# A change to a kernel

A Trainium2 kernel in raw Bass. Each change is traced through the code before it is run; then its result is given, and at the end why.

## The inputs

The reference program's inputs, by name, type and shape:

~~~text
x: float32 [4, 256, 256]
ctx_512: float32 [4, 256, 64]
mask_SxS2_bk1: bool [256, 256]
mask_BxS2_bf0: bool [4, 256]
L0_attn_wq: float32 [256, 2048]
L0_attn_wk: float32 [256, 512]
L0_attn_wv: float32 [256, 512]
L0_attn_wo: float32 [2048, 256]
L0_xattn_Wq: float32 [64, 64]
L0_xattn_bq: float32 [64]
L0_xattn_Wk: float32 [64, 64]
L0_xattn_bk: float32 [64]
L0_ffn_weight: float32 [256, 256]
L0_ffn_scale: float32 [256]
L0_ffn_expert_masks: float32 [32, 256, 256]
L0_ffn_router_w: float32 [32, 256]
~~~

## The kernel

This version passes the check below. Parts that the changes do not touch are left out, as marked.

~~~python
import concourse.bass as bass
from concourse import mybir
from contextlib import ExitStack
B, S, H = 4, 256, 256
NH, NG, D = 16, 4, 128
HG = NH // NG
CHUNK, NCH, TOPK = 32, 8, 4
E_N = 32
CTX = 64
P = 128
KC = H // P
TT = S // P
NT = B * TT
STEPS = NG * 2
SEGS = NT + E_N - 1
SEG_ROWS = (SEGS + 1) // 4
ROW = 264
# ... lines 18 to 21 left out
NCAND = NCH - 1
USES = {0: ["K", "Q", "V0", "V1"], 1: ["Q"], 2: ["K", "Q"], 3: ["Q"],
        4: ["K", "Q"], 5: ["Q"], 6: ["K", "Q"], 7: ["Q"]}
USE0 = {l: sum(len(USES[m]) for m in range(l)) for l in range(9)}
ROPE0 = {l: sum(u in ("K", "Q") for m in range(l) for u in USES[m]) for l in range(9)}
N_USE, N_ROPE, PRE = USE0[8], ROPE0[8], 3
# ... lines 28 to 36 stand in the diff
        def sb(name, shape, dt=fp32):
            return ctx.enter_context(nc.sbuf_tensor(name, shape, dt))
        def pb(name, shape, dt=fp32):
# ... lines 40 to 51 stand in the diff
        xscore = sb("xscore", [P, NT, ROW])
        xnrow = sb("xnrow", [P, TT, H])
        xnT_hi = sb("xnT_hi", [P, KC, S], f32r)
        xnT_lo = sb("xnT_lo", [P, KC, S], f32r)
        qs = sb("qs", [P, 2, 2, 2, S])
        qt, swap = qs[:, 0], qs[:, 1]
        kt = sb("kt", [P, 2, S + NCH])
        values = sb("values", [P, TT, NG * D])
        pp = sb("pp", [P, 4, 384])
        probs, pT = pp[:, 0:2], pp[:, 2:4]
        oT_hi = sb("oT_hi", [P, 2, S], f32r)
        oT_lo = sb("oT_lo", [P, 2, S], f32r)
        tab_sb = sb("tab_sb", [P, 4, S])
        cos_sb, sin_sb, cosq_sb, sinq_sb = (tab_sb[:, i] for i in range(4))
        con_all = sb("con_all", [P, 256 + P])
        con, id_sb = con_all[:, 0:256], con_all[:, 256:256 + P]
        id_bf = sb("id_bf", [P, P], bf16)
        ct_bf = sb("ct_bf", [P, 3, P], bf16)
        cau_bf, tri_bf = ct_bf[:, 0], ct_bf[:, 1:3]
        post = sb("post", [P, TT, H])
        bias_x = sb("bias_x", [P, TT, H], bf16)
        smask_sb = sb("smask_sb", [P, TT, S], u8)
        kmask_sb = sb("kmask_sb", [P, B, S], u8)
        small = sb("small", [P, 512])
        xw_all = sb("xw_all", [CTX, 2 * CTX + 2])
        xw_sb = xw_all[:, 0:2 * CTX].rearrange("p (a n) -> p a n", a=2)
        xb_sb = xw_all[:, 2 * CTX:2 * CTX + 2]
        ffn_sb = sb("ffn_sb", [P, KC * H + KC * E_N])
# ... lines 80 to 99 stand in the diff
        iota_j = con[:, 104:104 + SEGS]
        bound = con[:, 144:151]
        tile_no = con[:, 152:159]
        eps2, neg_half2 = con[:, 176:178], con[:, 178:180]
        token = con[:, 160:168]
        nm = [small[:, 4 * i:4 * i + 4] for i in range(2)]
# ... lines 106 to 122 left out
        lnm, lsum = small[:, 200:202], small[:, 202:204]
# ... lines 124 to 126 left out
        ot = banks[:, 6]
        y_flat = banks[:, 7]
        y = y_flat.rearrange("p (t n) -> p t n", t=TT)
        sums_flat = banks[:, :, :].rearrange("p b n -> p (b n)")[:, 2 * 512 - H:2 * 512 + (NT - 1) * H]
        x0_loaded, cross_loaded, masks_loaded = sem("x0_loaded"), sem("cross_loaded"), sem("masks_loaded")
        weight_loaded = [sem(f"weight_loaded{i}") for i in range(len(SLICES))]
        w_hi_ready, w_lo_ready = sem("w_hi_ready"), sem("w_lo_ready")
        normed_rows_ready, xnT_in_bank, xnT_hi_ready, xnT_lo_ready = sem("normed_rows_ready"), sem("xnT_in_bank"), sem("xnT_hi_ready"), sem("xnT_lo_ready")
        proj_filled, proj_read_by_act, proj_read_by_dve = sem("proj_filled"), sem("proj_read_by_act"), sem("proj_read_by_dve")
        sin_part_ready, rotation_done, chunk_sums_ready = sem("sin_part_ready"), sem("rotation_done"), sem("chunk_sums_ready")
        recips_ready = sem("recips_ready")
        scores_ready, row_min_ready, exp_ready, probs_ready = sem("scores_ready"), sem("row_min_ready"), sem("exp_ready"), sem("probs_ready")
        probsT_in_bank, probsT_ready = sem("probsT_in_bank"), sem("probsT_ready")
        product_in_bank, oT_hi_ready, oT_lo_ready, output_added = sem("product_in_bank"), sem("oT_hi_ready"), sem("oT_lo_ready"), sem("output_added")
        dve_softmax, dve_ternary, dve_norm, dve_post = sem("dve_softmax"), sem("dve_ternary"), sem("dve_norm"), sem("dve_post")
        x1_ready, x1_normed, x2_ready, cross_scored = sem("x1_ready"), sem("x1_normed"), sem("x2_ready"), sem("cross_scored")
        cross_max_ready, cross_exp_ready, x2_normed, x2T_in_bank = sem("cross_max_ready"), sem("cross_exp_ready"), sem("x2_normed"), sem("x2T_in_bank")
# ... lines 144 to 150 stand in the diff
        var_eps_ready, var_eps2_ready = sem("var_eps_ready"), sem("var_eps2_ready")
        stats_ready, rstd_ready, stats2_ready, rstd2_ready = sem("stats_ready"), sem("rstd_ready"), sem("stats2_ready"), sem("rstd2_ready")
# ... lines 153 to 159 stand in the diff
        def bank(l, name):
            return (PRE + USE0[l] + USES[l].index(name)) % 2
        def rope(b, l, name):
            return PRE + N_ROPE * b + ROPE0[l] + (0 if name == "K" or l % 2 else 1)
        def need(eng, s, n):
            if not isinstance(n, int) or n > 0:
# ... lines 166 to 171 left out
        def w(name, part):
            t = w_hi if part == 0 else w_lo
            return t[:, SLICES.index(name), :]
        PARTS = ((0, 0), (0, 1), (1, 0))
        def load_row(engine, table, r):
            return nc.values_load_multi_w_load_instructions(
                seg_i[0:1, table, bass.ds(4 * r, 4)], engines=[engine], min_val=0, max_val=((NT - 1) * H, E_N - 1, (NT - 1) * P)[table],
                skip_runtime_bounds_check_because="a tile is a count of at most NT - 1 edges, and an expert lies below E_N as the last edge does")[1]
        block = ctx.enter_context(nc.Block())
        def read_back(eng, m):
            eng.dma_start(xscore[:, 2 * m:2 * m + 2, :], scratch[2 * m * P:2 * (m + 1) * P].rearrange("(i p) n -> p i n", p=P)).then_inc(back[m], 16)
        @block.sync
        def _(sp):
# ... lines 185 to 188 left out
            def load_w(i):
                sp.dma_start(raw[SLICES[i]], wsrc[SLICES[i]]).then_inc(weight_loaded[i], 16)
            sp.dma_start(rows[:, 0:TT, 0:H], xr[:, 0:TT]).then_inc(x0_loaded, 16)
            load_w(0)
            load_w(1)
            sp.dma_start(tab_sb[:, :, :].rearrange("p a s -> p (a s)"), tables).then_inc(tables_loaded, 16)
            for i in range(2, len(SLICES)):
# ... lines 196 to 211 stand in the diff
        @block.gpsimd
        def _(pool):
            def inverse_std(mv_, rstd_, s_in, n, s_out, s_add):
                pool.wait_ge(s_in, n)
                nc.gpsimd.tensor_tensor(rstd_, mv_[:, :, 1], eps2, ALU.add).then_inc(s_add, 1)
                pool.wait_ge(s_add, n)
                nc.gpsimd.tensor_tensor(rstd_, rstd_, neg_half2, ALU.pow).then_inc(s_out, 1)
            def rotate(i, r, n_, width, dst):
                sw = swap[:, i % 2, 0:width, :]
                pool.wait_ge(proj_read_by_act, n_ + 1)
                nc.gpsimd.tensor_tensor(sw, sw, (sin_sb if width == 1 else sinq_sb)[:, :].unsqueeze(1).to_broadcast([P, width, S]), ALU.mult).then_inc(sin_part_ready, 1)
                pool.wait_ge(proj_read_by_dve, r + 1)
                pool.wait_ge(sin_part_ready, r + 1)
                nc.gpsimd.tensor_tensor(dst, dst, sw, ALU.add).then_inc(rotation_done, 1)
# ... lines 226 to 228 left out
            pool.dma_start(smask_sb[:, :, :], smask.rearrange("(t p) s -> p t s", p=P)).then_inc(key_masks_loaded, 16)
            pool.dma_start(kmask_sb[:, :, :].rearrange("p b s -> p (b s)"),
                           kmask.rearrange("b s -> (b s)").rearrange("(a n) -> a n", a=1).to_broadcast([P, B * S])).then_inc(key_masks_loaded, 16)
            pool.dma_start(ffn_sb[:, :], ffw).then_inc(ffn_loaded, 16)
            pool.dma_start(fs_sb[:, :], ffscale.rearrange("(a n) -> a n", a=1).to_broadcast([P, H])).then_inc(ffn_loaded, 16)
            pool.wait_ge(tables_loaded, 16)
# ... lines 235 to 243 stand in the diff
                                r = rope(b, l, name)
                                i = PRE + ROPE0[l] + (0 if name == "K" or l % 2 else 1)
                                n_ = use(b, l, name)
                                if name == "K":
                                    g = (l // 2 + 1) % NG
                                    rotate(i, r, n_, 1, kt[:, g % 2:g % 2 + 1, 0:S])
                                else:
                                    rotate(i, r, n_, 2, qt[:, l % 2])
                    if l == 0:
                        pool.wait_ge(masks_loaded, 32 * (b + 1))
# ... lines 254 to 260 stand in the diff
                        inverse_std(mv2, rstd2, stats2_ready, 2 * (b - 1) + (1 if l == 1 else 2), rstd2_ready, var_eps2_ready)
                    if not first and l == 2:
                        cross_scores(b - 1)
            def cross_scores(p):
                pool.wait_ge(x1_normed, p + 1)
                if isinstance(p, int) and p == 0:
                    pool.wait_ge(setup_by_act, 8)
                nc.gpsimd.tensor_tensor(post[:, :, :], post[:, :, :], xscore[:, bass.ds(TT * p, TT), 0:S], ALU.mult).then_inc(cross_scored, 1)
                pool.wait_ge(cross_scored, 2 * p + 1)
                pool.wait_ge(mask_bias_ready, 2 * p + 2)
                nc.gpsimd.tensor_tensor(post[:, :, :], post[:, :, :], bias_x[:, :, :], ALU.add).then_inc(cross_scored, 1)
# ... lines 272 to 275 left out
            nc.gpsimd.memset(bias_x[:, :, :], 0.0).then_inc(tl["zeros"], 1)
            for i in range(NT):
                if i == 0:
                    pool.wait_ge(tl["places"], 1)
                nc.gpsimd.indirect_dma_start(scratch, bass.IndirectOffsetOnAxis(slot_u[:, i:i + 1], 0),
                                             rows[:, i, :], None).then_inc(tl["scattered"], 16)
            pool.wait_ge(tl["tokens"], 1)
            for i in range(NT):
                pool.wait_ge(tl["finished"], i + 1)
                nc.gpsimd.indirect_dma_start(out, bass.IndirectOffsetOnAxis(tok_u[:, i:i + 1], 0),
                                             xscore[:, i, 0:H], None).then_inc(tl["written"], 16)
            pool.wait_ge(tl["written"], 16 * NT)
        @block.scalar
        def _(act):
            act.dma_start(con_all[:, :], consts).then_inc(consts_loaded, 16)
            act.dma_start(xw_all[:, :], xw).then_inc(cross_loaded, 16)
            act.dma_start(ctx_sb, ctxT).then_inc(cross_loaded, 16)
            def split_hi(i):
                act.wait_ge(weight_loaded[i], 16)
                nc.scalar.activation(w_hi[:, i, :], raw[SLICES[i]], ACT.Copy).then_inc(w_hi_ready, 1)
            def copy_ot(dst, s_):
                nc.scalar.activation(dst, ot[:, :], ACT.Copy).then_inc(s_, 1)
            def halves(i, r, n_, bk, width):
# ... lines 299 to 301 left out
                nc.scalar.activation(swap[0:64, i % 2, 0:width, :], src[64:128], ACT.Copy)
                nc.scalar.activation(swap[64:128, i % 2, 0:width, :], src[0:64], ACT.Copy).then_inc(proj_read_by_act, 1)
# ... lines 304 to 312 left out
            spare = [sc[:, 2, :], sc[:, 3, :], y[:, :, :].rearrange("p t n -> p (t n)"), ot[:, :]]
            for i in range(4):
                act.wait_ge(setup_by_pe, i + 1)
                nc.scalar.activation(xqk[:, i % 2, (i // 2) * 512:(i // 2 + 1) * 512], spare[i][0:CTX, :], ACT.Identity,
                                     bias=xb_sb[:, i % 2:i % 2 + 1]).then_inc(setup_by_act, 1)
            for i in range(NT // 2):
                act.wait_ge(setup_by_pe, 5 + i)
                nc.scalar.activation(xscore[:, 2 * i:2 * i + 2, 0:S], spare[i].rearrange("p (t n) -> p t n", t=2), ACT.Copy,
                                     scale=CTX ** -0.5).then_inc(setup_by_act, 1)
# ... lines 322 to 324 left out
            def body(b, first, last):
                for l in range(STEPS):
# ... lines 327 to 336 left out
                    if l == 5 and not last:
                        act.wait_ge(xnT_in_bank, b + 2)
                        nc.scalar.activation(xnT_hi[:, :, :].rearrange("p k s -> p (k s)"), proj[:, bank(6, "K"), :], ACT.Copy).then_inc(xnT_hi_ready, 1)
                    if not (first and l == 0):
# ... lines 341 to 343 left out
                        nc.scalar.activation(pT[:, :, :], sc[:, 2 * qq:2 * qq + 2, 0:384], ACT.Copy).then_inc(probsT_ready, 1)
# ... lines 345 to 347 left out
                    for h in range(2):
                        nc.scalar.activation(probs[:, h, 0:P], sc[:, 2 * q + h, 0:P], ACT.Exp, bias=nm[q][:, h:h + 1],
                                             scale=-1.0, accum_out=sums[q][:, h:h + 1])
                        last_i = nc.scalar.activation(probs[:, h, P:384], sc[:, 2 * q + h, P:384], ACT.Exp,
                                                      bias=nm[q][:, 2 + h:3 + h], scale=-1.0, accum_out=sums[q][:, 2 + h:3 + h])
# ... lines 353 to 357 left out
                    if not (first and l == 0) and not (last and l == 7):
                        product_hi()
                    act.wait_ge(recips_ready, v + 1)
                    for h in range(2):
                        nc.scalar.activation(probs[:, h, 0:P], probs[:, h, 0:P], ACT.Copy, scale=rsum[q][:, h:h + 1])
                        last_i = nc.scalar.activation(probs[:, h, P:384], probs[:, h, P:384], ACT.Copy, scale=rsum[q][:, 2 + h:3 + h])
# ... lines 364 to 366 left out
                    if first and l in LATE_HI:
                        split_hi(LATE_HI[l])
                    if l == 0:
                        for i, name in enumerate(("V0", "V1")):
                            act.wait_ge(proj_filled, use(b, 0, name) + 1)
                            nc.scalar.activation(values[:, i, :], proj[:, bank(0, name), :], ACT.Copy).then_inc(proj_read_by_act, 1)
                    if not first and l != 6 and not (last and l == 7):
                        post_act(b - 1, l)
            def post_act(p, l):
# ... lines 376 to 384 left out
                if l == 7:
                    act.wait_ge(expert_ready, p + 1)
                    for t in range(TT):
                        i = nc.scalar.activation(logit[:, t, :], logit[:, t, :], ACT.Exp, bias=lnm[:, t:t + 1],
                                                 accum_out=lsum[:, t:t + 1])
# ... lines 390 to 394 left out
            nc.scalar.activation(pT[:, :, :], sc[:, 2:4, 0:384], ACT.Copy).then_inc(probsT_ready, 1)
# ... lines 396 to 400 left out
                post_act(B - 1, l)
            act.wait_ge(tl["scattered"], 16 * NT)
            for m in range(1, NT // 2, 2):
                read_back(act, m)
            act.wait_ge(tl["expert_columns"], 1)
            nc.scalar.activation(expT[:, 0:4 * P], proj[:, 0], ACT.Copy)
# ... lines 407 to 414 stand in the diff
                return nc.vector.tensor_tensor(out_, a, b_, op)
            def carrier():
                dve.sem_inc(pace, 1)
            class Chain:
                def __init__(self, s, per):
                    self.s, self.per, self.base, self.n = s, per, 0, 0
# ... lines 421 to 432 left out
            def split_lo(i):
                dve.wait_ge(w_hi_ready, i + 1)
                nc.vector.tensor_tensor(w_lo[:, i, :], raw[SLICES[i]], w_hi[:, i, :].bitcast(fp32), ALU.subtract).then_inc(w_lo_ready, 1)
# ... lines 436 to 443 left out
            def row_apply(src, dst, mv_, rstd_, done):
                for t in range(TT):
                    i = nc.vector.tensor_scalar(dst[:, t, :], src[:, t, :], mv_[:, t, 0:1], rstd_[:, t:t + 1], ALU.subtract, ALU.mult)
# ... lines 447 to 449 left out
            def norm_stats(b):
# ... lines 451 to 455 left out
                row_stats(ln, rows[:, bass.ds(TT * b, TT), 0:H], bn, mv, stats_ready)
            def norm_apply(b):
                need(dve, xnT_in_bank, b)
                dve.wait_ge(rstd_ready, b + 1)
                row_apply(rows[:, bass.ds(TT * b, TT), 0:H], xnrow, mv, rstd, normed_rows_ready)
            def xt_lo(bank_):
                return nc.vector.tensor_tensor(xnT_lo[:, :, :].rearrange("p k s -> p (k s)"), bank_,
                                               xnT_hi[:, :, :].rearrange("p k s -> p (k s)").bitcast(fp32), ALU.subtract).then_inc(xnT_lo_ready, 1)
            def times_cos(n_, bk, width, dst):
                dve.wait_ge(proj_read_by_act, n_ + 1)
                tt(dst, proj[:, bk, 0:width * S].rearrange("p (h s) -> p h s", h=width),
                   (cos_sb if width == 1 else cosq_sb)[:, :].unsqueeze(1).to_broadcast([P, width, S]), ALU.mult).then_inc(proj_read_by_dve, 1)
            def chunk_sums(g, r):
                dve.wait_ge(rotation_done, r + 1)
                nc.vector.tensor_reduce(kt[:, g % 2, S:S + NCH], kt[:, g % 2, 0:S].rearrange("p (n c) -> p n c", c=CHUNK),
                                        AX.X, ALU.add).then_inc(chunk_sums_ready, 1)
# ... lines 472 to 481 left out
            xt_lo(ot[:, :])
# ... lines 483 to 493 left out
            def ternary():
                dve.wait_ge(ffn_loaded, 32)
                nc.vector.tensor_scalar(tern_flat, tern_flat, 2.0, 1.0, ALU.mult, ALU.min).then_inc(dve_ternary, 1)
                dve.wait_ge(dve_ternary, 1)
                nc.vector.tensor_scalar(tern_flat, tern_flat, -1.0, 12582912.0, ALU.max, ALU.add).then_inc(dve_ternary, 1)
# ... lines 499 to 505 stand in the diff
                q = l % 2
                s2 = sc[:, 2 * q:2 * q + 2, :]
                sm.at(v * SM_N)
                dve.wait_ge(scores_ready, v + 1)
                sm.count(tt(gate[:, :, 0:NCAND], cand.unsqueeze(1).to_broadcast([P, 2, NCAND]), s2[:, :, 384:384 + NCAND], ALU.subtract))
# ... lines 511 to 519 left out
                sm(nc.vector.scalar_tensor_tensor(selb[:, :, 0:NCAND], mark[:, :, 0:NCAND], PICKED, ncand.unsqueeze(1).to_broadcast([P, 2, NCAND]),
                                                  ALU.is_lt, ALU.mult), carry=True)
                for h in range(2):
                    view = s2[:, h, P:384].rearrange("p (n c) -> p n c", c=CHUNK)
                    i = nc.vector.tensor_tensor_reduce(out=view, in0=view, in1=selb[:, h].unsqueeze(2).to_broadcast([P, NCH, CHUNK]),
                                                       scale=1.0, scalar=3.0e38, op0=ALU.add, op1=ALU.min, accum_out=nm[q][:, 2 + h:3 + h])
# ... lines 526 to 529 left out
            def ot_lo(v1):
                dve.wait_ge(oT_hi_ready, v1 + 1)
                tt(oT_lo[:, :, :].rearrange("p k s -> p (k s)"), ot[:, :], oT_hi[:, :, :].rearrange("p k s -> p (k s)").bitcast(fp32),
                   ALU.subtract).then_inc(oT_lo_ready, 1)
            def body(b, first, last):
                for l in range(STEPS):
# ... lines 536 to 545 left out
                    if not first and l == 7:
# ... lines 547 to 552 left out
                    if not (first and l == 0):
# ... lines 554 to 556 left out
                    if first and l == 0:
                        ternary()
                    if first and l in LATE_LO:
                        split_lo(LATE_LO[l])
                    if l == 4 and not last:
                        norm_apply(b + 1)
                    if not first:
                        post_dve(b - 1, l)
                    if l == 3 and not last:
                        norm_stats(b + 1)
            POST_N = 7
# ... lines 568 to 573 stand in the diff
                nc.vector.tensor_copy(logit, ot[:, 0:TT * E_N].rearrange("p (t e) -> p t e", t=TT)).then_inc(logits_read, 1)
            def post_dve(p, l):
                base = p * POST_N
                r2 = rows[:, bass.ds(TT * p, TT), 0:H]
                if l == 1:
                    dve.wait_ge(output_added, STEPS * (p + 1))
                    tt(r2, r2, y[:, :, :], ALU.add).then_inc(x1_ready, 1)
# ... lines 581 to 583 left out
                if l == 0:
                    if isinstance(p, int) and p == 0 or not isinstance(p, int):
                        dve.wait_ge(key_masks_loaded, 32)
                    tt(bias_x[:, :, :], smask_sb[:, :, :], kmask_sb[:, bass.ds(p, 1), :].to_broadcast([P, TT, S]), ALU.max).then_inc(mask_bias_ready, 1)
                    dve.wait_ge(mask_bias_ready, 2 * p + 1)
                    nc.vector.tensor_scalar(bias_x[:, :, :], bias_x[:, :, :], NEG, None, ALU.mult).then_inc(mask_bias_ready, 1)
                if l == 2:
                    dve.wait_ge(rstd2_ready, 2 * p + 1)
                    row_apply(r2, post, mv2, rstd2, x1_normed)
                    if isinstance(p, int) and p == B - 1:
                        dve.wait_ge(x1_normed, B)
                        tt(post[:, :, :], post[:, :, :], xscore[:, TT * p:TT * (p + 1), 0:S], ALU.mult).then_inc(cross_scored, 1)
                        dve.wait_ge(cross_scored, 2 * p + 1)
                        for t in range(TT):
                            i = nc.vector.tensor_tensor_reduce(out=post[:, t, :], in0=post[:, t, :], in1=bias_x[:, t, :], scale=1.0,
                                                               scalar=2 * NEG, op0=ALU.add, op1=ALU.max, accum_out=xmx[:, t:t + 1])
                        i.then_inc(cross_scored, 1)
                if l == 3:
# ... lines 602 to 607 left out
                    nc.vector.tensor_scalar(xnm, xmx, -1.0, None, ALU.mult).then_inc(cross_max_ready, 1)
                if l == 4:
# ... lines 610 to 612 left out
                    pc(tt(xsum, xsum, xany, ALU.mult))
                    pc(nc.vector.reciprocal(xrs, xsum))
                    pc(tt(xrs, xrs, xany, ALU.mult))
                    for t in range(TT):
                        i = nc.vector.scalar_tensor_tensor(rows[:, bass.ds(TT * p + t, 1), 0:H].rearrange("p a n -> p (a n)"), post[:, t, :], xrs[:, t:t + 1],
                                                           rows[:, bass.ds(TT * p + t, 1), 0:H].rearrange("p a n -> p (a n)"), ALU.mult, ALU.add)
# ... lines 619 to 624 left out
                if l == 7:
# ... lines 626 to 633 left out
                    nc.vector.tensor_scalar(lnm, lg8x[:, :, 0], -1.0, None, ALU.mult)
                    dve.wait_ge(top_indexed, 2 * p + 2)
                    nc.vector.tensor_scalar(rows[:, bass.ds(TT * p, TT), 256:257].rearrange("p t a -> p (t a)"), idxx[:, :, 0],
                                            float(E_N - 1), None, ALU.min).then_inc(expert_ready, 1)
                    nc.vector.tensor_copy(rows[:, bass.ds(TT * p, TT), 259:260].rearrange("p t a -> p (t a)"), mv2[:, :, 0])
                    nc.vector.tensor_copy(rows[:, bass.ds(TT * p, TT), 260:261].rearrange("p t a -> p (t a)"), rstd2)
# ... lines 640 to 648 left out
            nc.vector.memset(seg_i[:, :, 0:1], 0).then_inc(tl["tables"], 1)
# ... lines 650 to 655 left out
            oh3 = oh.rearrange("p (e i) -> p i e", i=NT)
            tt(oh3, rows[:, :, 256].unsqueeze(2).to_broadcast([P, NT, E_N]), iota_e.unsqueeze(1).to_broadcast([P, NT, E_N]),
               ALU.is_equal).then_inc(tl["onehot"], 1)
# ... lines 659 to 663 left out
            run3 = run.rearrange("p (e i) -> p e i", e=E_N)
            tc(nc.vector.tensor_tensor_scan(run, cnt, zero256, 0.0, ALU.add, ALU.add))
            dve.wait_ge(tl["counts"], 2)
            wk1 = probs[:, 0, 0:256]
            tc(tt(wk1, proj[:, 0, 0:256], run, ALU.add))
            tc(tt(wk1, wk1, oh, ALU.mult))
            place = small[:, 0:NT]
            tc(nc.vector.tensor_reduce(place, wk1.rearrange("p (e i) -> p i e", i=NT), AX.X, ALU.add))
            nc.vector.tensor_copy(slot_u[:, :], place).then_inc(tl["places"], 1)
            q_c = swap[:, 0, 0, :].rearrange("p (i e) -> p i e", i=NT)
            incl = run3[:, :, NT - 1]
            tc(tt(q_c, incl.unsqueeze(1).to_broadcast([P, NT, E_N]), token.unsqueeze(2).to_broadcast([P, NT, E_N]), ALU.is_le))
            nc.vector.tensor_reduce(exp_q, q_c, AX.X, ALU.add).then_inc(tl["row_experts"], 1)
            edge_c = probs[:, 1, 0:7 * E_N].rearrange("p (i e) -> p i e", i=NT - 1)
            tc(tt(edge_c, incl.unsqueeze(1).to_broadcast([P, NT - 1, E_N]), bound.unsqueeze(2).to_broadcast([P, NT - 1, E_N]), ALU.is_lt))
            edge = small[:, 16:23]
            tc(nc.vector.tensor_reduce(edge, edge_c, AX.X, ALU.add))
            tc(tt(edge, edge, tile_no, ALU.add))
            seg_c = post[:, :, :].rearrange("p a b -> p (a b)")[:, 0:SEGS * (NT - 1)].rearrange("p (j i) -> p j i", i=NT - 1)
            tc(tt(seg_c, edge.unsqueeze(1).to_broadcast([P, SEGS, NT - 1]), iota_j.unsqueeze(2).to_broadcast([P, SEGS, NT - 1]), ALU.is_le))
            tile_f = small[:, 32:32 + SEGS]
            tc(nc.vector.tensor_reduce(tile_f, seg_c, AX.X, ALU.add))
            exp_f = small[:, 80:80 + SEGS]
            tc(tt(exp_f, iota_j, tile_f, ALU.subtract))
            nc.vector.tensor_scalar(seg_i[:, 0, 1:1 + SEGS], tile_f, float(H), None, ALU.mult)
            nc.vector.tensor_scalar(seg_i[:, 2, 1:1 + SEGS], tile_f, float(P), None, ALU.mult)
            nc.vector.tensor_copy(seg_i[:, 1, 1:1 + SEGS], exp_f).then_inc(tl["tables"], 1)
            def normalise(i):
                dve.wait_ge(back[i // 2], 16)
                if i > 3:
# ... lines 694 to 723 stand in the diff
                stage(r, False)
            stage(SEG_ROWS - 1, False, lambda k: finish(0, 0) if k == 0 else finish(1, 2) if k == 1 else None)
            finish(3, 4)
            finish(5, 6)
            finish(7, 7)
        @block.tensor
        def _(pe):
            mm = nc.tensor.matmul
            spare = [sc[:, 2, :], sc[:, 3, :], y[:, :, :].rearrange("p t n -> p (t n)"), ot[:, :]]
            def transposes(src, bank_):
                for t in range(TT):
                    for kc in range(KC):
                        i = nc.tensor.transpose(bank_[:, kc * S + t * P:kc * S + (t + 1) * P], src[:, t, kc * P:(kc + 1) * P], id_sb[:, :])
# ... lines 737 to 739 left out
            transposes(xnrow, ot).then_inc(xnT_in_bank, 1)
            def cross_attention():
                pe.wait_ge(cross_loaded, 32)
                for i in (0, 1, 2, 3):
                    if i == 3:
                        pe.wait_ge(xnT_lo_ready, 1)
                    mm(spare[i][0:CTX, :], xw_sb[:, i % 2, :], ctx_sb[:, (i // 2) * 512:(i // 2 + 1) * 512],
                       start=True, stop=True).then_inc(setup_by_pe, 1)
                for i in range(NT):
# ... lines 749 to 751 left out
                    xs = mm(spare[i // 2][:, (i % 2) * S:(i % 2 + 1) * S], xqk[:, 0, bb * S + t * P:bb * S + (t + 1) * P],
                            xqk[:, 1, bb * S:(bb + 1) * S], start=True, stop=True)
                    if i % 2:
                        xs.then_inc(setup_by_pe, 1)
# ... lines 756 to 762 left out
            def project(name, b, l, n_, bk, g):
                need(pe, proj_read_by_act, n_ - 1)
                need(pe, proj_read_by_dve, dve_seen(n_, b, l, name))
                if name == "K":
                    for n, (a, c) in enumerate(PARTS):
                        for kc in range(KC):
                            i = mm(proj[:, bk, 0:S], w("K", a)[:, kc * 512 + g * D:kc * 512 + (g + 1) * D],
                                   (xnT_hi if c == 0 else xnT_lo)[:, kc, :], start=(n + kc == 0), stop=(n == 2 and kc == KC - 1))
                elif name == "Q":
                    for h in range(2):
                        hh = 2 * (l % 2) + h
                        for n, (a, c) in enumerate(PARTS):
                            for kc in range(KC):
                                i = mm(proj[:, bk, h * S:(h + 1) * S], w(f"Q{g}", a)[:, kc * 512 + hh * D:kc * 512 + (hh + 1) * D],
                                       (xnT_hi if c == 0 else xnT_lo)[:, kc, :], start=(n + kc == 0), stop=(n == 2 and kc == KC - 1))
                else:
                    t = int(name[1])
                    for n, (a, c) in enumerate(PARTS):
                        for kc in range(KC):
                            i = mm(proj[:, bk, :], (xnT_hi if c == 0 else xnT_lo)[:, kc, t * P:(t + 1) * P],
                                   w("V", a)[:, kc * 512:(kc + 1) * 512], start=(n + kc == 0), stop=(n == 2 and kc == KC - 1))
                i.then_inc(proj_filled, 1)
            def scores(v, l):
                q, g = l % 2, l // 2
                need(pe, probsT_ready, v - 1)
                for h in range(2):
                    bk = sc[:, 2 * q + h, :]
                    mm(bk[:, 0:P], qt[:, q, h, 0:P], kt[:, g % 2, 0:P], start=True, stop=False)
                    mm(bk[:, 0:P], id_bf[:, :], cau_bf[:, :], start=False, stop=True)
                    mm(bk[:, P:P + S + NCH], qt[:, q, h, P:S], kt[:, g % 2, :], start=True, stop=False)
# ... lines 793 to 818 left out
            pe.wait_ge(w_lo_ready, 1)
            pe.wait_ge(xnT_lo_ready, 1)
            project("K", 0, 0, 0, 0, 0)
            pe.wait_ge(w_lo_ready, 2)
# ... lines 823 to 825 left out
            def body(b, first, last):
                for l in range(STEPS):
                    v = b * STEPS + l
                    def projections():
                        if last and l >= 6:
                            return
                        for name in USES[l]:
# ... lines 833 to 835 left out
                            if first:
                                pe.wait_ge(w_lo_ready, SLICES.index(f"Q{g}") + 1)
# ... lines 838 to 857 left out
                    if not first and l == 7:
# ... lines 859 to 864 left out
                    if not (first and l == 0) and not (last and l == 7):
                        transpose_probs(v - 1, (l - 1) % 2)
                    if not (first and l < 2):
                        if first and l % 2 == 0:
                            pe.wait_ge(w_lo_ready, SLICES.index(f"O{(l - 2) // 2}") + 1)
# ... lines 870 to 872 left out
                    if not (first and l == 0):
                        if not first and l == 7:
# ... lines 875 to 878 left out
                    if first and l == 7:
                        pe.wait_ge(w_lo_ready, len(SLICES))
                    if l == 0:
                        if first:
                            pe.wait_ge(w_lo_ready, 3)
                        for name in ("V0", "V1"):
                            project(name, b, 0, use(b, 0, name), bank(0, name), 0)
            def post_pe(p, l, v):
                if l == 6:
# ... lines 888 to 890 left out
                    transposes(post, ot).then_inc(x2T_in_bank, 1)
                if l == 7:
# ... lines 893 to 895 left out
                    for t in range(TT):
                        for kc in range(KC):
                            i = mm(ot[:, t * E_N:(t + 1) * E_N], post[:, kc, t * P:(t + 1) * P], rw_sb[:, kc, :], start=(kc == 0), stop=(kc == KC - 1))
# ... lines 899 to 909 left out
            mm(proj[:, 1, 0:256], tri_bf[:, 1], oh, start=True, stop=True).then_inc(tl["counts"], 1)
            mm(proj[:, 0, 0:256], tri_bf[:, 0], oh, start=True, stop=True).then_inc(tl["counts"], 1)
            pe.wait_ge(tl["row_experts"], 1)
            pe.wait_ge(tl["places"], 1)
            for i in range(NT):
                e_ = mm((proj[:, 0], y_flat)[i // 4][:, (i % 4) * P:(i % 4 + 1) * P], exp_q[:, i:i + 1].to_broadcast([P, P]), id_sb[:, :], start=True, stop=True)
            e_.then_inc(tl["expert_columns"], 1)
            pe.wait_ge(tl["zeros"], 1)
            pe.wait_ge(tl["scattered"], 16 * NT)
            for m in (1, 2, 3, 4, 5, 1, 2, 3):
                mm(banks[:, m, :], id_bf[:, :], bias_x[:, :, :].rearrange("p t s -> p (t s)"), start=True, stop=False, skip_group_check=True)
            def transpose_sorted(m):
                pe.wait_ge(tl["normed"], 2 * m + 2)
                need(pe, tl["sortedT"], m - 1)
                if m == 1:
# ... lines 925 to 931 stand in the diff
                cols = load_row(mybir.EngineType.PE, 0, r)
                exs = load_row(mybir.EngineType.PE, 1, r)
# ... lines 934 to 942 stand in the diff
            transpose_sorted(0)
            transpose_sorted(1)
            pe.wait_ge(tl["tables"], 2)
            pe.wait_ge(experts_ready, E_N)
            multiply(0, True, lambda k: transpose_sorted(k + 1))
            with pe.Fori(1, SEG_ROWS) as r:
                multiply(r, False)
def kernel(x, ctx_512, mask_SxS2_bk1, mask_BxS2_bf0, L0_attn_wq, L0_attn_wk, L0_attn_wv, L0_attn_wo, L0_xattn_Wq,
# ... lines 951 to 956 left out
    inv = (1.0 / np.float32(10000.0) ** (np.arange(0, D, 2, dtype=np.float32) / np.float32(D))).astype(np.float32)
    ang = (np.arange(S, dtype=np.float32)[:, None] * inv[None, :]).astype(np.float32)
    cos, sin = np.cos(ang).astype(np.float32).T, np.sin(ang).astype(np.float32).T
    p_, f_ = np.arange(P)[:, None], np.arange(P)[None, :]
    con = np.zeros((P, 256), np.float32)
# ... lines 962 to 964 left out
    con[:, 72:104] = np.arange(E_N)
    con[:, 104:104 + SEGS] = np.arange(SEGS)
    con[:, 144:151] = P * np.arange(1, NT)
    con[:, 152:159] = np.arange(1, NT)
    con[:, 176:178], con[:, 178:180] = EPS, -0.5
    con[:, 160:168] = P * np.arange(NT)[None, :] + p_
    def by_slices(a, cols):
        return lay(a.reshape(KC, P, -1, cols).transpose(1, 2, 0, 3).reshape(P, -1))
    c2, s2 = np.concatenate([cos, cos], 0), np.concatenate([-sin, sin], 0)
    arrays = {
        "x": lay(x),
        "ctxT": lay(ctx_512.reshape(B * S, CTX).T),
# ... lines 977 to 981 left out
        "wo": lay(L0_attn_wo.reshape(NH, D, H).transpose(1, 0, 2).reshape(D, NH * H)),
        "xw": lay(np.concatenate([L0_xattn_Wq.T, L0_xattn_Wk.T, L0_xattn_bq[:, None], L0_xattn_bk[:, None]], 1)),
        "ffw": lay(np.concatenate([by_slices(L0_ffn_weight.T, H), by_slices(L0_ffn_router_w.T, E_N)], 1)),
        "ffscale": lay(L0_ffn_scale),
        "masks": lay(L0_ffn_expert_masks.reshape(E_N, H, KC, P).transpose(3, 0, 2, 1).reshape(P, E_N * KC * H)),
        "tables": lay(np.concatenate([c2, s2, c2 * np.float32(-SCALE), s2 * np.float32(-SCALE)], 1)),
        "consts": lay(np.concatenate([con, np.eye(P, dtype=np.float32)], 1)),
        "causal": lay(np.concatenate([np.where(f_ <= p_, 0.0, -NEG), (p_ < f_) - 1.0, np.ones((P, P))], 1).astype(np.float32)),
# ... lines 990 to 995 left out
    out = nc.dram_tensor("out_0_dram", (B * S, H), mybir.dt.float32, kind="ExternalOutput").ap()
    scratch = nc.dram_tensor("scratch_rows", (B * S, ROW), mybir.dt.float32, kind="Internal").ap()
    program(nc, *args, out, scratch)
    r = run_bass_kernel_spmd(nc, [feeds], core_ids=[0])
    return r.results[0]["out_0_dram"].reshape(B, S, H)
~~~

## The check

Each version is built for the chip and then run in the instruction-level simulator with its race detector on. The run must end, and the outputs must be finite and agree with the reference within bounds. A version can fail by a data race, a semaphore race, a deadlock, NaN or inf, wrong values, a read of memory that it has not written, or a refusal by the build. The simulator fills memory that was never written with NaN and refuses most reads of bytes that still belong to an earlier tile.

## Change 1, to the kernel above

~~~diff
--- before.py
+++ after.py
@@ -28,9 +28,9 @@
 SLICES = ["K", "Q0", "V", "Q1", "O0", "Q2", "Q3", "O1", "O2", "O3"]
 LATE_HI = {0: 6, 1: 7, 2: 8, 3: 9}
 LATE_LO = {0: 5, 1: 6, 2: 7, 3: 8, 4: 9}
-RAW_E = 12
+XN_UNIT = 2048.0
 def program(nc, x, ctxT, smask, kmask, wq, wk, wv, wo, xw, ffw, ffscale, masks, tables, consts, causal, out, scratch):
-    fp32, f32r, bf16 = mybir.dt.float32, mybir.dt.float32r, mybir.dt.bfloat16
+    fp32, f32r, bf16, fp16 = mybir.dt.float32, mybir.dt.float32r, mybir.dt.bfloat16, mybir.dt.float16
     u32, i32, u8 = mybir.dt.uint32, mybir.dt.int32, mybir.dt.uint8
     ALU, ACT, AX = mybir.AluOpType, mybir.ActivationFunctionType, mybir.AxisListType
     with ExitStack() as ctx:
@@ -40,12 +40,13 @@
             return ctx.enter_context(nc.psum_tensor(name, shape, dt))
         def sem(name):
             return ctx.enter_context(nc.semaphore(name))
-        experts = sb("experts", [P, E_N, KC, H])
+        experts = sb("experts", [P, E_N, KC, H], fp16)
         exp_flat = experts[:, :, :, :].rearrange("p e k o -> p (e k o)")
-        raw0 = RAW_E * KC * H
+        spill = sb("spill", [P, 2048])
+        setup_in = sb("setup_in", [CTX, 3072])
         raw = {}
         for i, name in enumerate(SLICES):
-            raw[name] = exp_flat[:, raw0 + i * 1024:raw0 + (i + 1) * 1024]
+            raw[name] = exp_flat[:, i * 2048:(i + 1) * 2048].bitcast(fp32) if i < 8 else spill[:, (i - 8) * 1024:(i - 7) * 1024]
         w_hi = sb("w_hi", [P, len(SLICES), 1024], f32r)
         w_lo = sb("w_lo", [P, len(SLICES), 1024], f32r)
         rows = sb("rows", [P, NT, ROW])
@@ -80,20 +81,23 @@
         tern = ffn_sb[:, 0:KC * H].rearrange("p (k o) -> p k o", k=KC)
         rw_sb = ffn_sb[:, KC * H:KC * (H + E_N)].rearrange("p (k e) -> p k e", k=KC)
         tern_flat = tern[:, :, :].rearrange("p k o -> p (k o)")
+        tern_h = sb("tern_h", [P, KC * H], fp16)
         fs_sb = sb("fs_sb", [P, H])
-        ctx_sb = experts[0:CTX, 6:8, :, :].rearrange("p e k o -> p (e k o)")
+        ctx_sb = setup_in[:, 0:1024]
         slot_u = sb("slot_u", [P, NT], u32)
         tok_u = sb("tok_u", [P, NT], u32)
         seg_i = sb("seg_i", [P, 3, 4 * SEG_ROWS], i32)
         ct_f = probs[:, 0, :]
         lg8x = sb("lg8x", [P, TT, 8])
         idxx = sb("idxx", [P, TT, 8], u32)
-        xqk = experts[0:CTX, 8:12, :, :].rearrange("p e k o -> p (e k o)").rearrange("p (a n) -> p a n", a=2)
+        xqk = setup_in[:, 1024:3072].rearrange("p (a n) -> p a n", a=2)
         oh = xnrow[:, 0, 0:NT * E_N // 2].bitcast(bf16)
         zero256 = cos_sb
-        sortedT = qs[:, :, :, :, :].rearrange("p a b c s -> p a (b c s)")
-        expT = values[:, :, :].rearrange("p t n -> p (t n)")
-        stage_x = pp[:, :, :].rearrange("p a n -> p (a n)")[:, 0:4 * H].rearrange("p (s k n) -> p s k n", s=4, k=KC)
+        sortedT = qs[:, :, :, :, :].rearrange("p a b c s -> p (a b c s)").bitcast(fp16).rearrange("p (x k n) -> p x k n", x=2, k=KC)
+        expT = values[:, :, :].rearrange("p t n -> p (t n)").bitcast(fp16)[:, 0:NT * P]
+        stage_x = pp[:, :, :].rearrange("p a n -> p (a n)")[:, 0:4 * H].bitcast(fp16).rearrange("p (s x k n) -> p s x k n", s=4, x=2, k=KC)
+        stage_m = pp[:, :, :].rearrange("p a n -> p (a n)")[:, 4 * H:4 * H + 2 * P].bitcast(fp16).rearrange("p (s n) -> p s n", s=4)
+        weighted = spill[:, :].rearrange("p (i n) -> p i n", i=NT)
         cand = con[:, 0:7]
         ncand = con[:, 8:15]
         iota_e = con[:, 72:104]
@@ -144,7 +148,7 @@
         x2T_ready = sem("x2T_ready")
         top_found, top_indexed = sem("top_found"), sem("top_indexed")
         logits_in_bank, logits_read, expert_ready, logit_exp_ready = sem("logits_in_bank"), sem("logits_read"), sem("expert_ready"), sem("logit_exp_ready")
-        row_facts_ready = sem("row_facts_ready")
+        row_facts_ready, unit_ready = sem("row_facts_ready"), sem("unit_ready")
         x_rest_loaded, consts_loaded, tables_loaded, ffn_loaded = sem("x_rest_loaded"), sem("consts_loaded"), sem("tables_loaded"), sem("ffn_loaded")
         causal_loaded = sem("causal_loaded")
         mask_bias_ready, pace = sem("mask_bias_ready"), sem("pace")
@@ -153,7 +157,7 @@
         key_masks_loaded, experts_ready = sem("key_masks_loaded"), sem("experts_ready")
         setup_by_pe, setup_by_act, setup_by_dve = sem("setup_by_pe"), sem("setup_by_act"), sem("setup_by_dve")
         tl = {n: sem("tl_" + n) for n in ("onehot", "counts", "chain", "places", "scattered", "tokens", "row_experts", "normed", "transposed",
-                                          "sortedT", "expert_columns", "expT", "zeros", "tables", "segment", "staged", "finished", "written")}
+                                          "sortedT", "expert_columns", "expT", "zeros", "tables", "segment", "masked", "staged", "sortedT_hi", "scaled", "finished", "written")}
         back = [sem(f"tl_back{m}") for m in range(NT // 2)]
         def use(b, l, name):
             return PRE + N_USE * b + USE0[l] + USES[l].index(name)
@@ -196,16 +200,6 @@
                 load_w(i)
                 if i == 3:
                     sp.dma_start(rows[:, TT:NT, 0:H], xr[:, TT:NT]).then_inc(x_rest_loaded, 16)
-            for i in range(8):
-                if 4 * i == RAW_E:
-                    sp.wait_ge(w_lo_ready, len(SLICES))
-                    sp.wait_ge(w_hi_ready, len(SLICES))
-                if i == 1:
-                    sp.wait_ge(setup_by_pe, 8)
-                if i % 2 == 0 and i > 0:
-                    sp.wait_ge(masks_loaded, 16 * i)
-                sp.dma_start(experts[:, 4 * i:4 * i + 4].rearrange("p e k o -> p (e k o)"),
-                             masks[:, 4 * i * KC * H:4 * (i + 1) * KC * H]).then_inc(masks_loaded, 16)
             sp.wait_ge(tl["scattered"], 16 * NT)
             for m in range(0, NT // 2, 2):
                 read_back(sp, m)
@@ -235,9 +229,19 @@
             rotate(0, 0, 0, 1, kt[:, 0:1, 0:S])
             rotate(1, 1, 1, 2, qt[:, 0])
             rotate(2, 2, 2, 2, qt[:, 1])
+            def load_masks(i):
+                pool.wait_ge(w_lo_ready, i + 1)
+                pool.dma_start(experts[:, 4 * i:4 * i + 4].rearrange("p e k o -> p (e k o)"),
+                               masks[:, 4 * i * KC * H:4 * (i + 1) * KC * H]).then_inc(masks_loaded, 16)
+            load_masks(0)
+            load_masks(1)
             def body(b, first, last):
                 for l in range(STEPS):
                     v = b * STEPS + l
+                    if first and l in (3, 5, 7):
+                        pool.wait_ge(masks_loaded, 16 * (l - 1))
+                        load_masks(l - 1)
+                        load_masks(l)
                     if not (last and l >= 6):
                         for name in USES[l]:
                             if name in ("K", "Q"):
@@ -254,7 +258,7 @@
                     if first and l == 0:
                         pool.wait_ge(dve_ternary, 4)
                     e_ap = experts[:, bass.ds(b * STEPS + l, 1), :, :].rearrange("p a k o -> p (a k o)")
-                    nc.gpsimd.tensor_tensor(e_ap, e_ap, tern_flat, ALU.mult).then_inc(experts_ready, 1)
+                    nc.gpsimd.tensor_tensor(e_ap, e_ap, tern_h[:, :], ALU.mult).then_inc(experts_ready, 1)
                     if l == 3 and not last:
                         inverse_std(mv, rstd, stats_ready, b + 2, rstd_ready, var_eps_ready)
                     if not first and l in (1, 4):
@@ -407,8 +411,9 @@
             nc.scalar.activation(expT[:, 4 * P:NT * P], y_flat, ACT.Copy).then_inc(tl["expT"], 1)
             for m in range(NT // 2):
                 act.wait_ge(tl["transposed"], m + 1)
-                nc.scalar.activation(sortedT[:, :, 2 * m * P:2 * (m + 1) * P].rearrange("p k (i s) -> p i k s", i=2),
-                                     (ot[:, :] if m % 2 == 0 else y_flat).rearrange("p (i k s) -> p i k s", i=2, k=KC), ACT.Copy).then_inc(tl["sortedT"], 1)
+                nc.scalar.activation(sortedT[:, 0, :, 2 * m * P:2 * (m + 1) * P],
+                                     (ot[:, :] if m % 2 == 0 else y_flat).rearrange("p (k s) -> p k s", k=KC), ACT.Copy,
+                                     scale=XN_UNIT).then_inc(tl["sortedT_hi"], 1)
         @block.vector
         def _(dve):
             def tt(out_, a, b_, op):
@@ -499,7 +504,7 @@
                 dve.wait_ge(dve_ternary, 2)
                 nc.vector.tensor_scalar(tern_flat, tern_flat, 12582912.0, None, ALU.subtract).then_inc(dve_ternary, 1)
                 dve.wait_ge(dve_ternary, 3)
-                tt(tern[:, :, :], tern[:, :, :], fs_sb[:, :].unsqueeze(1).to_broadcast([P, KC, H]), ALU.mult).then_inc(dve_ternary, 1)
+                nc.vector.tensor_copy(tern_h[:, :], tern_flat).then_inc(dve_ternary, 1)
             SM_N = 5
             sm = Chain(dve_softmax, SM_N)
             def softmax_max(v, l):
@@ -568,6 +573,8 @@
             pc = Chain(dve_post, POST_N)
             def top_weight(p):
                 dve.wait_ge(logit_exp_ready, p + 1)
+                nc.vector.tensor_scalar(lsum, lsum, XN_UNIT, None, ALU.mult).then_inc(unit_ready, 1)
+                dve.wait_ge(unit_ready, p + 1)
                 nc.vector.reciprocal(rows[:, bass.ds(TT * p, TT), 257:258].rearrange("p t a -> p (t a)"), lsum).then_inc(row_facts_ready, 1)
             def take_logits(p):
                 dve.wait_ge(logits_in_bank, p + 1)
@@ -694,30 +701,54 @@
                     dve.wait_ge(tl["transposed"], i // 2 - 1)
                 nc.vector.tensor_scalar((xnrow, post)[(i // 2) % 2][:, i % 2, :], xscore[:, i, 0:H], xscore[:, i, 259:260], xscore[:, i, 260:261],
                                         ALU.subtract, ALU.mult).then_inc(tl["normed"], 1)
+            def sorted_lo(m):
+                dve.wait_ge(tl["sortedT_hi"], m + 1)
+                nc.vector.scalar_tensor_tensor(sortedT[:, 1, :, 2 * m * P:2 * (m + 1) * P],
+                                               (ot[:, :] if m % 2 == 0 else y_flat).rearrange("p (k s) -> p k s", k=KC), XN_UNIT,
+                                               sortedT[:, 0, :, 2 * m * P:2 * (m + 1) * P],
+                                               ALU.mult, ALU.subtract).then_inc(tl["sortedT"], 1)
             def stage(r, first, between=None):
                 cols = load_row(mybir.EngineType.DVE, 2, r)
-                for k in range(1 if first else 0, 4):
+                begin = 1 if first else 0
+                def mask(k):
                     j = 4 * r + k - 1
+                    nc.vector.tensor_scalar(stage_m[:, k], expT[:, bass.ds(cols[k], P)], exp_f[:, bass.ds(j, 1)], None,
+                                            ALU.is_equal).then_inc(tl["masked"], 1)
+                if first:
+                    dve.wait_ge(tl["expT"], 1)
+                mask(begin)
+                for k in range(begin, 4):
+                    j = 4 * r + k - 1
+                    if k < 3:
+                        mask(k + 1)
                     if isinstance(j, int) and j < NT:
                         dve.wait_ge(tl["sortedT"], j // 2 + 1)
-                        dve.wait_ge(tl["expT"], 1)
                     need(dve, tl["segment"], j - 3)
-                    nc.vector.scalar_tensor_tensor(stage_x[:, k], expT[:, bass.ds(cols[k], P)].unsqueeze(1).to_broadcast([P, KC, P]), exp_f[:, bass.ds(j, 1)],
-                                                   sortedT[:, :, bass.ds(cols[k], P)], ALU.is_equal, ALU.mult).then_inc(tl["staged"], 1)
+                    dve.wait_ge(tl["masked"], j + 1)
+                    tt(stage_x[:, k].rearrange("p x k n -> p (x k) n"), sortedT[:, :, :, bass.ds(cols[k], P)].rearrange("p x k n -> p (x k) n"),
+                       stage_m[:, k].unsqueeze(1).to_broadcast([P, 2 * KC, P]), ALU.mult).then_inc(tl["staged"], 1)
                     if between and k < 3:
                         between(k)
             def finish(first_tile, last_tile):
                 dve.wait_ge(tl["segment"], E_N + last_tile)
                 for i in range(first_tile, last_tile + 1):
-                    nc.vector.scalar_tensor_tensor(xscore[:, i, 0:H], sums_flat[:, i * H:(i + 1) * H], xscore[:, i, 257:258],
-                                                   xscore[:, i, 0:H], ALU.mult, ALU.add).then_inc(tl["finished"], 1)
+                    nc.vector.scalar_tensor_tensor(weighted[:, i, :], sums_flat[:, i * H:(i + 1) * H], xscore[:, i, 257:258],
+                                                   fs_sb[:, :], ALU.mult, ALU.mult).then_inc(tl["scaled"], 1)
+                for i in range(first_tile, last_tile + 1):
+                    dve.wait_ge(tl["scaled"], i + 1)
+                    tt(xscore[:, i, 0:H], weighted[:, i, :], xscore[:, i, 0:H], ALU.add).then_inc(tl["finished"], 1)
             def normalise_pair(m):
                 normalise(2 * m)
                 normalise(2 * m + 1)
             normalise_pair(0)
             normalise_pair(1)
+            sorted_lo(0)
             dve.wait_ge(tl["tables"], 2)
-            stage(0, True, lambda k: normalise_pair(k + 1))
+            def next_pair(k):
+                normalise_pair(k + 1)
+                sorted_lo(k)
+            stage(0, True, next_pair)
+            sorted_lo(3)
             stage(1, False)
             nc.vector.tensor_copy(tok_u[:, :], xscore[:, :, 258]).then_inc(tl["tokens"], 1)
             with dve.Fori(2, SEG_ROWS - 1) as r:
@@ -925,7 +956,7 @@
                     pe.wait_ge(tl["expT"], 1)
                 for i in (2 * m, 2 * m + 1):
                     for kc in range(KC):
-                        t_ = nc.tensor.transpose((ot[:, :] if m % 2 == 0 else y_flat)[:, ((i % 2) * KC + kc) * P:((i % 2) * KC + kc + 1) * P],
+                        t_ = nc.tensor.transpose((ot[:, :] if m % 2 == 0 else y_flat)[:, (kc * 2 + i % 2) * P:(kc * 2 + i % 2 + 1) * P],
                                                  (xnrow, post)[m % 2][:, i % 2, kc * P:(kc + 1) * P], id_sb[:, :])
                 t_.then_inc(tl["transposed"], 1)
             def multiply(r, first, between=None):
@@ -934,9 +965,10 @@
                 for k in range(1 if first else 0, 4):
                     j = 4 * r + k - 1
                     pe.wait_ge(tl["staged"], j + 1)
-                    for kc in range(KC):
-                        i = mm(sums_flat[:, bass.ds(cols[k], H)], stage_x[:, k, kc, :],
-                               experts[:, bass.ds(exs[k], 1), kc, :].rearrange("p a n -> p (a n)"), start=False, stop=False, skip_group_check=True)
+                    for part in range(2):
+                        for kc in range(KC):
+                            i = mm(sums_flat[:, bass.ds(cols[k], H)], stage_x[:, k, part, kc, :],
+                                   experts[:, bass.ds(exs[k], 1), kc, :].rearrange("p a n -> p (a n)"), start=False, stop=False, skip_group_check=True)
                     i.then_inc(tl["segment"], 1)
                     if between and k < 3:
                         between(k)
~~~

### Trace

1. Hunks in diff order.
   - Constants: `RAW_E` goes; `XN_UNIT = 2048.0` and `fp16` arrive.
   - `experts` becomes fp16. New `spill` [128, 2048] and `setup_in` [64, 3072]; `raw` moves.
   - `tern_h`, `ctx_sb`, `xqk`, `sortedT`, `expT`, `stage_x`, `stage_m`, `weighted` are new or recast.
   - Semaphores `unit_ready`, `masked`, `sortedT_hi`, `scaled` are added.
   - The sync queue loses the mask loads; the Pool queue gains `load_masks`.
   - The Pool product uses `tern_h`. ACT writes scaled hi halves.
   - `ternary` ends in a copy; `top_weight` scales `lsum`.
   - DVE gets `sorted_lo`, `mask`, a split `stage`, and a two-step `finish`.
   - PE changes the transpose columns and runs 2 × 2 matmuls per segment.

2. Space and shapes. `experts` holds 32·2·256 = 16384 elements, 64 KiB before and 32 KiB now. `spill` adds 8 KiB, `setup_in` 12 KiB and `tern_h` 1 KiB, so the total falls. `raw[i]` for i < 8 is 2048 fp16 elements, i.e. 1024 fp32, exactly experts 4i..4i+3. Slices 8 and 9 fill `spill`. `qs` has 2048 fp32 = 4096 fp16 = 2·2·1024. `values` gives 2048 fp16, of which 1024 are used. `stage_x` takes fp32 0..1023 of `pp` (4·2·2·128 fp16), and `stage_m` takes 1024..1279 (4·128 fp16) out of 1536. All fit.

3. Can a mask load overwrite a raw slice still being read? `load_masks(i)` waits `w_lo_ready` ≥ i+1. The increment comes from `split_lo(i)`, which reads `raw` after `w_hi_ready` ≥ i+1, and `split_hi(i)` waited for the weight load. Load, ACT read and DVE read thus all precede it. The removed sync waits guarded this same overlap and the old place of `ctx_sb`/`xqk`; the latter now sit in `setup_in`, which no mask load touches.

4. Is the cast legal? The load converts fp32 to fp16 and is issued from Pool. The Trainium skill's DMA page ties casts to that queue, so the move off sync is required and is made.

5. `masks_loaded`: loads 0 and 1 are in flight together, yet the only wait is the full 32. At l = 3 the Pool waits 32 and issues 2, 3; at l = 5 it waits 64 and issues 4, 5; at l = 7 it waits 96 and issues 6, 7. Batch b waits 32(b+1): 32, 64, 96, 128. Every issue follows a complete earlier total, so a partial count from a later DMA cannot meet an earlier wait. The `w_lo_ready` values needed are 3, 4 at l = 3, 5, 6 at l = 5, and 7, 8 at l = 7. `LATE_LO` supplies slices 5..9 at DVE steps 0..4, and nothing there needs the Pool's later steps. No cycle is visible.

6. Ternary weights: after the round trick `tern_flat` is -1, 0 or 1, exact in fp16. The copy is the fourth `dve_ternary` increment, and the Pool still waits for 4. But does the scale vanish? `finish` multiplies by `fs_sb`, which was broadcast over k before and so depends on the output column alone; factoring it out is exact algebra. Masks in fp16 are exact if they are 0 or 1; their values are not printed.

7. `top_weight`: the scale writes `lsum`, incs `unit_ready`, and the wait p+1 precedes the reciprocal. ACT's next write follows a later `expert_ready` from DVE; the exact call place is left out. The weight is 1/(2048·sum), which undoes the factor put on `sortedT`.

8. Could fp16 overflow? A normalised row of 256 has magnitude at most about 16, so 2048·16 = 32768, below fp16's maximum. The low half is the rounding remainder, so the pair keeps roughly 22 bits.

9. Transpose layout: PE writes column (kc·2 + i%2)·128, so the bank is k-major with 256 columns per k. ACT and `sorted_lo` both read it as `"p (k s) -> p k s"`, matching destination `[256m, 256m+256)`. `sorted_lo` has one PSUM input and one SBUF input, allowed for VectorE.

10. Bank reuse: could PE write `ot` for pair 2 while pair 0 is read? It needs `sortedT` ≥ 1, which `sorted_lo(0)` gives after its own read, itself after `sortedT_hi` ≥ 1 from ACT. For m = 3, `sortedT` ≥ 2 covers `y_flat`. ACT and DVE reads of one bank are ordered by the same semaphore, so no collision.

11. Deadlock run. DVE normalises pairs 0, 1; PE transposes 0 and, after `expT`, 1; ACT gives `sortedT_hi` 1; `sorted_lo(0)` gives `sortedT` 1.
    - Stage 0, k = 1: j = 0 staged; pair 2 normalised (`normed` 6); `sorted_lo(1)` needs `transposed` 2, already issued without need of staging.
    - k = 2: j = 1 staged; pair 3 normalised; `sorted_lo(2)` needs `transposed` 3, for which PE needs staged 1, `normed` 6, `sortedT` 1: all present.
    - k = 3: j = 2 needs `sortedT` 2, present. `sorted_lo(3)` needs PE's pair 3: staged 2, `normed` 8, `sortedT` 2, present.
    - Row 1 reaches j = 6, needing 4, present.

    The order closes without a cycle.

12. `masked`: stage 0 makes masks j = 0, 1, 2, counts 1..3; row 1's `mask(0)` is j = 3, count 4, and its wait is j+1 = 4. The middle row r = 5 starts at j = 19, count 20; the last, r = 9, ends at j = 38, count 39. When slot 0 of `stage_m` is rewritten, the previous row's read is followed by mask 3 and its wait, so that read is retired. `stage_x` reuse keeps `need(dve, tl["segment"], j - 3)`, covering the matmuls of j−4. The tile at segment j is at most j, so its pair is ready.

13. Old bytes: `q_c` lies in `sortedT`'s x = 1 half. PE waits `row_experts` before any `transposed`, hence before `sorted_lo`. `stage_m` lies in `pT`, last read by products whose output DVE has already added. `spill` was read before the final `w_lo_ready`.

14. `finish`: `scaled` counts 0..7 in order; each add waits i+1, and `finished` fires after the add. `weighted` is [8, 256] in `spill`. Both matmul operands are fp16, with fp32 PSUM sums and the same zeroed columns.

15. Weighing. No race, cycle or shape fault survives. The riskiest new access is the double reading of `ot`/`y_flat` by ACT and then DVE before PE rewrites them; `need(pe, tl["sortedT"], m - 1)` with the increment moved to `sorted_lo` closes it. Remaining doubt lies in mask values and in lines left out. The forecast is a pass.

Verdict before the run: it passes the check (chance of passing: 84 in 100).

### Result

The version passed the check. It also gave the right result on a Trainium2 chip.

## Why change 1 passed

A near version failed with a semaphore race:

~~~text
SemaphoreRace: Pool (I-4690) waits for semaphore $102 masks_loaded >= 64, which can be met by Pool (I-120) (incremented it to 48), Pool (I-133) (incremented it to 64) and also by Pool (I-166) (incremented it to 112), Pool (I-179) (incremented it to 128): on hardware the wait may pass after either.
~~~

From that version to this one:

~~~diff
--- before.py
+++ after.py
@@ -239,5 +239,7 @@
                 for l in range(STEPS):
                     v = b * STEPS + l
-                    if first and l >= 2:
+                    if first and l in (3, 5, 7):
+                        pool.wait_ge(masks_loaded, 16 * (l - 1))
+                        load_masks(l - 1)
                         load_masks(l)
                     if not (last and l >= 6):
~~~

The place that could most easily have broken is the count on `masks_loaded`. All eight mask loads increment one semaphore by 16, and batch b needs only loads 2b and 2b+1, so its wait is `32 * (b + 1)`.

The removed sync loop held later pairs back with `sp.wait_ge(masks_loaded, 16 * i)`. This version keeps that with `pool.wait_ge(masks_loaded, 16 * (l - 1))` at l = 3, 5, 7. It waits for 32, 64 and 96 before loads 2 and 3, 4 and 5, 6 and 7. Loads 4 to 7 therefore cannot help the count reach 64.

The near version has `if first and l >= 2:` with no such wait, so loads 2 to 7 are issued at l = 2 to 7 and may be in flight together. Its message says the wait for 64 can be met by the increments to 48 and 64, likely loads 2 and 3, and also by those to 112 and 128, likely loads 6 and 7. Batch 1 could then multiply experts 8 to 15 before they land.

The rule is stated by the Trainium skill's DMA page: with two DMAs in flight on one semaphore, the later one's early engine completions can fill the count. The message applies it to this wait, and the pairwise wait in the code satisfies it.

The trace in hindsight. The forecast was right. Step 5 decided it: its waits of 32, 64 and 96 and its line "a partial count from a later DMA cannot meet an earlier wait" are the real reason.

Step 3 is false in "The removed sync waits guarded this same overlap and the old place of `ctx_sb`/`xqk`": a fourth removed wait, `sp.wait_ge(masks_loaded, 16 * i)`, guarded the count. Step 15 put the main risk elsewhere, calling the double reading of `ot`/`y_flat` "the riskiest new access": the near version broke at `masks_loaded`.

Step 6 left the mask values open; the correct results settle that fp16 serves for the tested masks. Step 7 rested on an unseen call place of `top_weight`, step 5 partly on unseen DVE lines; the pass settles both for the checked run.

To carry over. When several DMAs share one semaphore and are moved to another queue, check that the wait which kept later DMAs from being issued before an earlier total was reached moves with them, or that they are issued after the wait that needs that total.
